# A change to a kernel

A Trainium2 kernel in Tile for eight cores. Each change is traced through the code before it is run; then its result is given, and at the end why.

## The inputs

From the reference program:

~~~python
kernel_name = 'mk_cond_seq_d1_seqx_r2_88543b'
~~~

The reference program's inputs, by name, type and shape, before any split over the cores:

~~~text
x: bfloat16 [4, 1024, 512]
cond_1024: bfloat16 [4, 512]
L0_cond_ln_g: bfloat16 [512]
L0_cond_ln_b: bfloat16 [512]
L0_cond_Wg: bfloat16 [512, 512]
L0_cond_bg: bfloat16 [512]
L0_cond_Wb: bfloat16 [512, 512]
L0_cond_bb: bfloat16 [512]
L0_cond_Wqkv: bfloat16 [1536, 512]
L0_cond_bqkv: bfloat16 [1536]
L0_cond_Wp: bfloat16 [512, 512]
L0_cond_bp: bfloat16 [512]
L0_cond_W1: bfloat16 [2048, 512]
L0_cond_b1: bfloat16 [2048]
L0_cond_W2: bfloat16 [512, 2048]
L0_cond_b2: bfloat16 [512]
~~~

## The kernel

This version passes the check below. Lines that stand in the diff are not repeated here, as marked.

~~~python
import concourse.bass as bass
import concourse.tile as tile
from concourse import mybir
from concourse.libnrt import (
    PhysicalAddress,
    get_dma_mask_from_physical,
    logical_to_physical_core_id,
)
from concourse.masks import make_identity
BF = mybir.dt.bfloat16
F32 = mybir.dt.float32
ACTF = mybir.ActivationFunctionType
# ... lines 13 to 21 stand in the diff
        "cond_1024": (("core_a", "core_b"), None),
    }
def _peer(arm, rank):
    lg = arm.logical - arm.logical % 8 + rank
    phys = logical_to_physical_core_id(lg, arm.node_id_4)
    pa = PhysicalAddress.from_phys(phys, node_id=arm.node_id_4)
    mask = get_dma_mask_from_physical(arm.pa.phys, phys)
# ... lines 29 to 37 stand in the diff
        tc.sbuf_pool(name="work", bufs=2) as wp,
        tc.psum_pool(name="ps_s", bufs=2) as ps_s,
# ... lines 40 to 315 stand in the diff
~~~

## The check

Each version is built for the chip and then run in the instruction-level simulator with its race detector on. The run must end, and the outputs must be finite and agree with the reference within bounds. A version can fail by a data race, a semaphore race, a deadlock, NaN or inf, wrong values, a read of memory that it has not written, or a refusal by the build. The simulator fills memory that was never written with NaN and refuses most reads of bytes that still belong to an earlier tile. Tile gives a tile its slot at its first write; tiles of one tag take their slots in the order in which the code first writes them, while other ready work may be reordered; a deadlock over slots is found when the kernel is built.

## Change 1, to the kernel above

~~~diff
--- before.py
+++ after.py
@@ -13,9 +13,12 @@
 ALU = mybir.AluOpType
 POOL = mybir.EngineType.Pool
 SP = mybir.EngineType.SP
+PE = mybir.EngineType.PE
+ACT = mybir.EngineType.Activation
+DVE = mybir.EngineType.DVE
 EPS = 1e-5
 SHIFT = 64.0
-QTILES = ((0, 3), (3, 1))
+INV = 1.0 / 512.0 ** 0.5
 def input_shard_spec():
     return {
         "x": (("core_a", "core_b"), "hbm", None),
@@ -29,9 +32,6 @@
     return pa.pnc, pa.rid, mask
 def kernel(tc, ins, outs):
     nc = tc.nc
-    x, cond = ins["x"], ins["cond_1024"]
-    out = outs[0]
-    W = lambda n: ins["L0_cond_" + n]
     with (
         tc.sbuf_pool(name="const", bufs=1) as cp,
         tc.sbuf_pool(name="pbuf", bufs=6) as pp,
@@ -40,276 +40,454 @@
         tc.psum_pool(name="ps_o", bufs=1) as ps_o,
         tc.psum_pool(name="ps_m", bufs=1) as ps_m,
     ):
-        KV = [cp.tile([128, 512 + 4 * 132], BF, name=f"kv{g}") for g in range(4)]
-        KVr = [cp.tile([128, 512 + 4 * 132], BF, name=f"kvr{g}") for g in range(4)]
-        rx = [cp.tile([128, 7, 512], BF, name=f"rx{t}") for t in range(4)]
-        yt = [cp.tile([128, 512], BF, name=f"y{t}") for t in range(4)]
+        k = _Kernel()
+        k.tc, k.nc, k.ins, k.out = tc, nc, ins, outs[0]
+        k.cp, k.pp, k.wp, k.ps_s, k.ps_o, k.ps_m = cp, pp, wp, ps_s, ps_o, ps_m
+        k.KV = [[cp.tile([128, 512 + 4 * 132], BF, name=f"kv{s}{g}") for g in range(4)] for s in range(2)]
+        k.rx = [cp.tile([128, 7, 512], BF, name=f"rx{t}") for t in range(3)]
+        k.rx3 = [cp.tile([128, 7, 256], BF, name=f"rx3{t}") for t in range(2)]
+        k.y = [cp.tile([128, 512], BF, name=f"y{t}") for t in range(3)]
+        k.y3 = [cp.tile([128, 256], BF, name=f"y3{t}") for t in range(2)]
         with tc.collective(
             replica_groups=[list(range(8))],
-            shared_outs=[t[:] for t in KVr] + [t[:] for t in rx],
-            sems=8,
+            shared_outs=[t[:] for t in k.KV[1] + k.rx + k.rx3],
+            sems=9,
         ) as cc:
-            _body(tc, ins, out, cc, cp, pp, wp, ps_s, ps_o, ps_m, KV, KVr, rx, yt)
-def _body(tc, ins, out, cc, cp, pp, wp, ps_s, ps_o, ps_m, KV, KVr, rx, yt):
-    nc = tc.nc
-    x, cond = ins["x"], ins["cond_1024"]
-    W = lambda n: ins["L0_cond_" + n]
-    wg = cp.tile([128, 4, 512], BF, name="wg")
-    wb = cp.tile([128, 4, 512], BF, name="wb")
-    wp_n = cp.tile([128, 4, 512], BF, name="wp_n")
-    wq_n = cp.tile([128, 4, 3, 512], BF, name="wq_n")
-    xs = cp.tile([128, 4, 512], BF, name="xs")
-    condb = cp.tile([128, 512], BF, name="condb")
-    vecs = cp.tile([4, 4 * 128 + 384], BF, name="vecs")
-    bpb = cp.tile([128, 512], BF, name="bpb")
-    xr = x[0, :, :].rearrange("(t p) d -> p t d", p=128)
-    wqr = W("Wqkv")[:, :].rearrange("(t p c) d -> p t c d", t=4, c=3)
-    nat = lambda n: W(n)[:, :].rearrange("(t p) d -> p t d", p=128)
-    nc.sync.dma_start(out=condb[:], in_=cond[0:1, :].partition_broadcast(128) if hasattr(cond[0:1, :], "partition_broadcast") else cond[0:1, :].to_broadcast([128, 512]))
-    nc.scalar.dma_start(out=wg[:], in_=nat("Wg"))
-    nc.sync.dma_start(out=xs[:, 0:2, :], in_=xr[:, 0:2, :])
-    nc.sync.dma_start(out=xs[:, 2:4, :], in_=xr[:, 2:4, :])
-    nc.scalar.dma_start(out=wq_n[:, 0, :, :], in_=wqr[:, 0, :, :])
-    for i, n in enumerate(("ln_g", "ln_b", "bg", "bb")):
-        nc.gpsimd.dma_start(out=vecs[:, i * 128:(i + 1) * 128], in_=W(n)[:].rearrange("(t p) -> t p", t=4))
-    nc.gpsimd.dma_start(out=vecs[:, 512:896], in_=W("bqkv")[:].rearrange("(t p) -> t p", t=4))
-    nc.sync.dma_start(out=wb[:], in_=nat("Wb"))
-    for g in range(1, 4):
-        nc.sync.dma_start(out=wq_n[:, g, :, :], in_=wqr[:, g, :, :])
-    nc.sync.dma_start(out=wp_n[:], in_=nat("Wp"))
-    bp1 = W("bp")[:].rearrange("(o d) -> o d", o=1)
-    nc.sync.dma_start(out=bpb[:], in_=bp1.partition_broadcast(128) if hasattr(bp1, "partition_broadcast") else bp1.to_broadcast([128, 512]))
-    ident = cp.tile([128, 128], BF, name="ident")
-    make_identity(nc, ident[:])
-    ident4 = ident[0:4, 0:4]
-    identf = cp.tile([128, 128], F32, name="identf")
-    nc.gpsimd.tensor_copy(out=identf[:], in_=ident[:])
-    onesf = cp.tile([128, 128], F32, name="onesf")
-    nc.gpsimd.memset(onesf[:], 1.0)
-    for g in range(4):
-        vv = KV[g][:, 512:].rearrange("p (t h e) -> p t h e", t=4, h=4)
-        nc.gpsimd.memset(vv[:, :, :, 32:33], 1.0)
-    vps = ps_m.tile([128, 1024], BF, name="vps", tag="m")
-    for i in range(4):
-        nc.tensor.transpose(vps[:, i * 4:(i + 1) * 4], vecs[:, i * 128:(i + 1) * 128], ident4)
-    bq3 = vecs[:, 512:896].rearrange("t (p c) -> t p c", c=3)
-    for c in range(3):
-        nc.tensor.transpose(vps[:, 16 + c * 4:20 + c * 4], bq3[:, :, c], ident4)
-    vT = cp.tile([128, 28], F32, name="vT")
-    nc.vector.tensor_copy(out=vT[:], in_=vps[:, 0:28])
-    lng, lnb, bg, bb = (vT[:, i * 4:(i + 1) * 4] for i in range(4))
-    bq, bv = vT[:, 16:20], vT[:, 24:28]
-    gam = cp.tile([128, 4], F32, name="gam")
-    bet = cp.tile([128, 4], F32, name="bet")
-    for src, dst in ((wg, gam), (wb, bet)):
-        for t in range(4):
-            junk = wp.tile([128, 512], BF, name="junk")
-            nc.vector.scalar_tensor_tensor(
-                out=junk[:], in0=src[:, t, :], scalar=1.0, in1=condb[:],
-                op0=ALU.mult, op1=ALU.mult, accum_out=dst[:, t:t + 1])
-    A = cp.tile([128, 4], F32, name="A")
-    C = cp.tile([128, 4], F32, name="C")
-    Cb = cp.tile([128, 4], BF, name="Cb")
-    nc.vector.tensor_add(out=gam[:], in0=gam[:], in1=bg)
-    nc.vector.tensor_mul(out=A[:], in0=gam[:], in1=lng)
-    nc.vector.tensor_add(out=bet[:], in0=bet[:], in1=bb)
-    nc.vector.tensor_mul(out=C[:], in0=gam[:], in1=lnb)
-    nc.vector.tensor_add(out=C[:], in0=C[:], in1=bet[:])
-    nc.vector.tensor_copy(out=Cb[:], in_=C[:])
-    epst = cp.tile([128, 1], F32, name="epst")
-    nc.vector.memset(epst[:], EPS)
-    mv = cp.tile([128, 4, 2], F32, name="mv")
-    for t in range(4):
-        st = wp.tile([128, 6], F32, name="st")
-        nc.vector.bn_stats(out=st[:], in_=xs[:, t, :])
-        nc.vector.bn_aggr(out=mv[:, t, :], in_=st[:])
-    lnv = cp.tile([128, 4], F32, name="lnv")
-    rstd = cp.tile([128, 4], F32, name="rstd")
-    nc.scalar.activation(lnv[:], mv[:, :, 1], ACTF.Ln, bias=epst[:])
-    nc.scalar.activation(rstd[:], lnv[:], ACTF.Exp, scale=-0.5)
-    xh = cp.tile([128, 4, 512], BF, name="xh")
-    for t in range(4):
-        nc.vector.tensor_scalar(out=xh[:, t, :], in0=xs[:, t, :], scalar1=mv[:, t, 0:1],
-                                scalar2=rstd[:, t:t + 1], op0=ALU.subtract, op1=ALU.mult)
-    hT = cp.tile([128, 4, 512], BF, name="hT")
-    for k in range(4):
-        tp = ps_s.tile([128, 3072], BF, name="tp", tag="s")
-        for t in range(4):
-            nc.tensor.transpose(tp[:, t * 128:(t + 1) * 128], xh[:, t, k * 128:(k + 1) * 128], ident[:])
-        nc.vector.tensor_scalar(out=hT[:, k, :], in0=tp[:, 0:512], scalar1=A[:, k:k + 1],
-                                scalar2=None, op0=ALU.mult)
-    wT = cp.tile([128, 4, 3, 4, 128], BF, name="wT")
-    qT = cp.tile([128, 4, 512], BF, name="qT")
-    qb = cp.tile([128, 4], F32, name="qb")
-    vb = cp.tile([128, 4], F32, name="vb")
-    def make_wT(g):
+            k.cc = cc
+            with tc.manual_schedule(engines={PE, ACT, DVE, POOL}):
+                k.head()
+                k.main()
+class _Kernel:
+    def W(self, n):
+        return self.ins["L0_cond_" + n]
+    def head(self):
+        tc, nc, cp, wp = self.tc, self.nc, self.cp, self.wp
+        W = self.W
+        x, cond = self.ins["x"], self.ins["cond_1024"]
+        wg = cp.tile([128, 4, 512], BF, name="wg")
+        wb = cp.tile([128, 4, 512], BF, name="wb")
+        wp_n = self.wp_n = cp.tile([128, 4, 512], BF, name="wp_n")
+        wq_n = self.wq_n = cp.tile([128, 4, 3, 512], BF, name="wq_n")
+        xs = self.xs = cp.tile([128, 4, 512], BF, name="xs")
+        condb = cp.tile([128, 512], BF, name="condb")
+        vecs = cp.tile([4, 4 * 128 + 384], BF, name="vecs")
+        bpb = self.bpb = cp.tile([128, 512], BF, name="bpb")
+        xr = x[0, :, :].rearrange("(t p) d -> p t d", p=128)
+        wqr = W("Wqkv")[:, :].rearrange("(t p c) d -> p t c d", t=4, c=3)
+        nat = lambda n: W(n)[:, :].rearrange("(t p) d -> p t d", p=128)
+        v4 = lambda n: W(n)[:].rearrange("(t p) -> t p", t=4)
+        nc.scalar.dma_start(out=condb[:], in_=cond[0:1, :].partition_broadcast(128))
+        nc.scalar.dma_start(out=wg[:], in_=nat("Wg"))
+        nc.scalar.dma_start(out=wq_n[:, 0, :, :], in_=wqr[:, 0, :, :])
+        nc.sync.dma_start(out=xs[:, 0:2, :], in_=xr[:, 0:2, :])
+        nc.sync.dma_start(out=xs[:, 2:4, :], in_=xr[:, 2:4, :])
+        for i, n in enumerate(("ln_g", "bg", "ln_b", "bb")):
+            nc.sync.dma_start(out=vecs[:, i * 128:(i + 1) * 128], in_=v4(n))
+        nc.sync.dma_start(out=vecs[:, 512:896], in_=v4("bqkv"))
+        nc.sync.dma_start(out=wb[:], in_=nat("Wb"))
+        for g in range(1, 4):
+            nc.sync.dma_start(out=wq_n[:, g, :, :], in_=wqr[:, g, :, :])
+        nc.sync.dma_start(out=wp_n[:], in_=nat("Wp"))
+        nc.sync.dma_start(out=bpb[:], in_=W("bp")[:].rearrange("(o d) -> o d", o=1).partition_broadcast(128))
+        zer = cp.tile([128, 512], BF, name="zer")
+        nc.vector.memset(zer[:], 0.0)
+        ident = self.ident = cp.tile([128, 128], BF, name="ident")
+        make_identity(nc, ident[:])
+        ident4 = ident[0:4, 0:4]
+        ones1 = self.ones1 = cp.tile([1, 128], BF, name="ones1")
+        nc.vector.memset(ones1[:], 1.0)
+        epst = cp.tile([128, 1], F32, name="epst")
+        nc.vector.memset(epst[:], EPS)
+        for g in range(4):
+            vv = self.KV[0][g][:, 512:].rearrange("p (t h e) -> p t h e", t=4, h=4)
+            nc.vector.memset(vv[:, :, :, 32:33], 1.0)
+        nhalf = self.nhalf = cp.tile([128, 4], F32, name="nhalf")
+        nc.vector.memset(nhalf[:], -0.5)
+        warm = cp.tile([128, 1], F32, name="warm")
+        nc.scalar.activation(warm[:], epst[:], ACTF.Exp)
+        wps = self.ps_o.tile([128, 512], F32, name="wps", tag="o")
+        def busy(n):
+            for _ in range(n):
+                nc.tensor.matmul(wps[:], lhsT=zer[:, 0:128], rhs=zer[:], start=True, stop=True, skip_group_check=True)
+        wT = self.wT = cp.tile([128, 4, 3, 4, 128], BF, name="wT")
+        hT = self.hT = cp.tile([128, 4, 512], BF, name="hT")
+        self.qT = cp.tile([128, 4, 512], BF, name="qT")
+        self.qb = cp.tile([128, 4], F32, name="qb")
+        self.vb = cp.tile([128, 4], F32, name="vb")
+        gam = cp.tile([128, 4], F32, name="gam")
+        bet = cp.tile([128, 4], F32, name="bet")
+        A = self.A = cp.tile([128, 4], F32, name="A")
+        C = self.C = cp.tile([128, 4], F32, name="C")
+        Cb = self.Cb = cp.tile([128, 4], BF, name="Cb")
+        mv = cp.tile([128, 4, 2], F32, name="mv")
+        rstd = cp.tile([128, 4], F32, name="rstd")
+        xh = cp.tile([128, 4, 512], BF, name="xh")
+        gm = cp.tile([128, 8, 512], BF, name="gm")
+        vT = cp.tile([128, 28], F32, name="vT")
+        lng, bg, lnb, bb = (vT[:, i * 4:(i + 1) * 4] for i in range(4))
+        self.bq, self.bv = vT[:, 16:20], vT[:, 24:28]
+        def accum(i, src, dst):
+            jk = wp.tile([128, 512], BF, name="jk", tag="jk")
+            nc.scalar.activation(jk[:], src, ACTF.Copy, accum_out=dst)
+        tw = self.ps_s.tile([128, 3, 1024], BF, name="tw", tag="s")
+        busy(8)
+        for c in (1, 0, 2):
+            for k in range(4):
+                nc.tensor.transpose(tw[:, c, k * 128:(k + 1) * 128], wq_n[:, 0, c, k * 128:(k + 1) * 128], ident[:])
+        vps = self.ps_m.tile([128, 1024], BF, name="vps", tag="m")
+        for i in range(4):
+            nc.tensor.transpose(vps[:, i * 4:(i + 1) * 4], vecs[:, i * 128:(i + 1) * 128], ident4)
+        bq3 = vecs[:, 512:896].rearrange("t (p c) -> t p c", c=3)
         for c in range(3):
-            tp = ps_m.tile([128, 1024], BF, name="wtp", tag="m")
+            nc.tensor.transpose(vps[:, 16 + c * 4:20 + c * 4], bq3[:, :, c], ident4)
+        busy(5)
+        for t in (0, 1):
+            nc.gpsimd.tensor_mul(out=gm[:, t, :], in0=wg[:, t, :], in1=condb[:])
+        for t in range(4):
+            st = wp.tile([128, 6], F32, name="st", tag="st")
+            nc.vector.bn_stats(out=st[:], in_=xs[:, t, :])
+            nc.vector.bn_aggr(out=mv[:, t, :], in_=st[:])
+        ve = cp.tile([128, 4], F32, name="ve")
+        nc.vector.tensor_scalar(out=ve[:], in0=mv[:, :, 1], scalar1=EPS, scalar2=None, op0=ALU.add)
+        nc.gpsimd.tensor_tensor(out=rstd[:], in0=ve[:], in1=nhalf[:], op=ALU.pow)
+        for t in (2, 3):
+            nc.vector.tensor_mul(out=gm[:, t, :], in0=wg[:, t, :], in1=condb[:])
+        nc.vector.tensor_copy(out=vT[:], in_=vps[:, 0:28])
+        for t in range(4):
+            nc.gpsimd.tensor_mul(out=gm[:, 4 + t, :], in0=wb[:, t, :], in1=condb[:])
+        accum(0, gm[:, 0, :], gam[:, 0:1])
+        nc.scalar.activation(wT[:, 0, 1, :, :], tw[:, 1, 0:512], ACTF.Copy)
+        accum(1, gm[:, 1, :], gam[:, 1:2])
+        nc.scalar.activation(wT[:, 0, 0, :, :], tw[:, 0, 0:512], ACTF.Copy)
+        accum(2, gm[:, 2, :], gam[:, 2:3])
+        accum(3, gm[:, 3, :], gam[:, 3:4])
+        nc.scalar.activation(wT[:, 0, 2, :, :], tw[:, 2, 0:512], ACTF.Copy)
+        for t in range(4):
+            nc.vector.tensor_scalar(out=xh[:, t, :], in0=xs[:, t, :], scalar1=mv[:, t, 0:1],
+                                    scalar2=rstd[:, t:t + 1], op0=ALU.subtract, op1=ALU.mult)
+            if t == 2:
+                nc.vector.tensor_add(out=gam[:], in0=gam[:], in1=bg)
+                nc.vector.tensor_mul(out=A[:], in0=gam[:], in1=lng)
+        th = self.ps_s.tile([128, 3, 2, 512], BF, name="th", tag="s")
+        for t in range(4):
             for k in range(4):
-                nc.tensor.transpose(tp[:, k * 128:(k + 1) * 128], wq_n[:, g, c, k * 128:(k + 1) * 128], ident[:])
-            nc.vector.tensor_copy(out=wT[:, g, c, :, :], in_=tp[:, 0:512])
-    def project(g):
-        bps = ps_m.tile([128, 512], F32, name="bps", tag="m")
+                nc.tensor.transpose(th[:, k // 2, k % 2, t * 128:(t + 1) * 128], xh[:, t, k * 128:(k + 1) * 128], ident[:])
+        for k in range(4):
+            if k % 2 == 0:
+                nc.vector.tensor_scalar(out=hT[:, k, :], in0=th[:, k // 2, k % 2, :], scalar1=A[:, k:k + 1],
+                                        scalar2=None, op0=ALU.mult)
+            else:
+                nc.scalar.activation(hT[:, k, :], th[:, k // 2, k % 2, :], ACTF.Copy, scale=A[:, k:k + 1])
+        tv = self.ps_m.tile([128, 2, 512], BF, name="tv", tag="m")
+        for i, c in enumerate((1, 0)):
+            for k in range(4):
+                nc.tensor.transpose(tv[:, i, k * 128:(k + 1) * 128], wq_n[:, 1, c, k * 128:(k + 1) * 128], ident[:])
+        pj = self.ps_s.tile([128, 3, 512], F32, name="pj0", tag="s")
+        for k in range(4):
+            nc.tensor.matmul(pj[:, 0, :], lhsT=wT[:, 0, 1, k, :], rhs=hT[:, k, :], start=(k == 0), stop=(k == 3))
+        for t in range(4):
+            accum(4 + t, gm[:, 4 + t, :], bet[:, t:t + 1])
+        nc.vector.tensor_copy(out=self.KV[0][0][:, 0:512], in_=pj[:, 0, :])
+        for k in range(4):
+            nc.tensor.matmul(pj[:, 1, :], lhsT=wT[:, 0, 0, k, :], rhs=hT[:, k, :], start=(k == 0), stop=(k == 3))
+        nc.vector.tensor_add(out=bet[:], in0=bet[:], in1=bb)
+        nc.vector.tensor_mul(out=C[:], in0=gam[:], in1=lnb)
+        nc.vector.tensor_add(out=C[:], in0=C[:], in1=bet[:])
+        nc.vector.tensor_copy(out=Cb[:], in_=C[:])
+        for i, c in enumerate((1, 0)):
+            nc.scalar.activation(wT[:, 1, c, :, :], tv[:, i, :], ACTF.Copy)
+        b = self.ps_o.tile([128, 512], F32, name="b0", tag="o")
+        self.bias_mm(0, b)
+        nc.vector.tensor_scalar(out=self.qT[:, 0, :], in0=pj[:, 1, :], scalar1=self.qb[:, 0:1], scalar2=None, op0=ALU.add)
+        for t in range(4):
+            for k in range(4):
+                nc.tensor.matmul(pj[:, 2, t * 128:(t + 1) * 128], lhsT=hT[:, k, t * 128:(t + 1) * 128],
+                                 rhs=wT[:, 0, 2, k, :], start=(t == 0 and k == 0), stop=(k == 3), skip_group_check=True)
+        self.v_evac(0, pj[:, 2, :])
+        scr = nc.dram_tensor("ac_scr", [2, 512], F32)
+        self.Abc = cp.tile([128, 512], F32, name="Abc")
+        self.Cbc = cp.tile([128, 512], F32, name="Cbc")
+        for i, (v, dst) in enumerate(((A, self.Abc), (C, self.Cbc))):
+            nc.sync.dma_start(out=scr[i, :].rearrange("(k p) -> p k", p=128), in_=v[:])
+            nc.sync.dma_start(out=dst[:], in_=scr[i:i + 1, :].partition_broadcast(128))
+    def bias_mm(self, g, b):
+        nc = self.nc
         for i, c in enumerate((0, 2)):
             for k in range(4):
-                nc.tensor.matmul(bps[:, i:i + 1], lhsT=wT[:, g, c, k, :], rhs=Cb[:, k:k + 1],
+                nc.tensor.matmul(b[:, i:i + 1], lhsT=self.wT[:, g, c, k, :], rhs=self.Cb[:, k:k + 1],
                                  start=(i == 0 and k == 0), stop=(k == 3), skip_group_check=True)
-        nc.vector.tensor_add(out=qb[:, g:g + 1], in0=bps[:, 0:1], in1=bq[:, g:g + 1])
-        nc.vector.tensor_add(out=vb[:, g:g + 1], in0=bps[:, 1:2], in1=bv[:, g:g + 1])
-        for c in (1, 0):
-            pj = ps_m.tile([128, 512], F32, name="pj", tag="m")
-            for k in range(4):
-                nc.tensor.matmul(pj[:], lhsT=wT[:, g, c, k, :], rhs=hT[:, k, :], start=(k == 0), stop=(k == 3))
-            if c == 0:
-                nc.vector.tensor_scalar(out=qT[:, g, :], in0=pj[:], scalar1=qb[:, g:g + 1], scalar2=None, op0=ALU.add)
+        nc.vector.tensor_add(out=self.qb[:, g:g + 1], in0=b[:, 0:1], in1=self.bq[:, g:g + 1])
+        nc.vector.tensor_scalar(out=self.vb[:, g:g + 1], in0=b[:, 1:2], scalar1=self.bv[:, g:g + 1], scalar2=INV,
+                                op0=ALU.add, op1=ALU.mult)
+    def v_evac(self, g, ps):
+        nc, cc = self.nc, self.cc
+        vv = self.KV[0][g][:, 512:].rearrange("p (t h e) -> p t h e", t=4, h=4)
+        nc.vector.tensor_copy(out=vv[:, :, :, 0:32], in_=ps.rearrange("p (t h e) -> p t h e", t=4, h=4))
+        for arm in self.tc.SwitchCoreId([POOL]):
+            pid, rid, mask = _peer(arm, (arm.logical % 8) ^ 1)
+            cc.remote_dma(self.KV[1][g][:], self.KV[0][g][:], remote_sem=cc.sems[g], pid=pid, routing_id=rid,
+                          dma_engine_mask=mask)
+        cc.wait_inc(cc.sems[g], 16, acquire=[self.KV[1][g][:]])
+    def wT_piece(self, g, c):
+        nc = self.nc
+        m = self.ps_m.tile([128, 1024], BF, name="wtp", tag="m")
+        for k in range(4):
+            nc.tensor.transpose(m[:, k * 128:(k + 1) * 128], self.wq_n[:, g, c, k * 128:(k + 1) * 128], self.ident[:])
+        nc.vector.tensor_copy(out=self.wT[:, g, c, :, :], in_=m[:, 0:512])
+    def wpT_piece(self, c):
+        nc = self.nc
+        m = self.ps_m.tile([128, 1024], BF, name="wptp", tag="m")
+        for d in range(4):
+            nc.tensor.transpose(m[:, d * 128:(d + 1) * 128], self.wp_n[:, d, c * 128:(c + 1) * 128], self.ident[:])
+        nc.vector.tensor_copy(out=self.wpT[:, c, :], in_=m[:, 0:512])
+    def bias_piece(self, g):
+        self.bias_mm(g, self.ps_m.tile([128, 512], F32, name="bps", tag="m"))
+    def proj_pieces(self, g, c):
+        nc, st = self.nc, {}
+        def piece(k):
+            self.open = k < 3
+            if k == 0:
+                st["m"] = self.ps_m.tile([128, 512], F32, name="pj", tag="m")
+            m = st["m"]
+            if c < 2:
+                nc.tensor.matmul(m[:], lhsT=self.wT[:, g, c, k, :], rhs=self.hT[:, k, :], start=(k == 0), stop=(k == 3))
             else:
-                nc.vector.tensor_copy(out=KV[g][:, 0:512], in_=pj[:])
-        pv = ps_m.tile([128, 512], F32, name="pvj", tag="m")
-        for t in range(4):
-            for k in range(4):
-                nc.tensor.matmul(pv[:, t * 128:(t + 1) * 128], lhsT=hT[:, k, t * 128:(t + 1) * 128],
-                                 rhs=wT[:, g, 2, k, :], start=(t == 0 and k == 0), stop=(k == 3), skip_group_check=True)
-        vv = KV[g][:, 512:].rearrange("p (t h e) -> p t h e", t=4, h=4)
-        nc.vector.tensor_copy(out=vv[:, :, :, 0:32], in_=pv[:].rearrange("p (t h e) -> p t h e", t=4, h=4))
-        for arm in tc.SwitchCoreId([POOL]):
-            pid, rid, mask = _peer(arm, (arm.logical % 8) ^ 1)
-            cc.remote_dma(KVr[g][:], KV[g][:], remote_sem=cc.sems[g], pid=pid, routing_id=rid, dma_engine_mask=mask)
-        cc.wait_inc(cc.sems[g], 16, acquire=[KVr[g][:]])
-    o_sb = cp.tile([128, 4, 512], BF, name="o_sb")
-    INV = 1.0 / (512.0 ** 0.5)
-    def fills(ph, g):
-        q0, nq = QTILES[ph]
-        per = 4 // nq if nq < 3 else 1
-        res = []
-        for src in (0, 1):
-            for k0 in range(0, 4, per):
-                for h in range(4):
-                    res.append((g, h, [(src, k0 + i) for i in range(per)]))
-        return res
-    def attention(ph, groups, hook=None):
-        q0, nq = QTILES[ph]
-        wid = nq * 128
-        seq = [f for g in groups for f in fills(ph, g)]
-        opsum = {}
-        first = {}
-        left = {g: sum(len(f[2]) for f in seq if f[0] == g) * nq for g in groups}
-        for i in range(0, len(seq), 3):
-            sl = seq[i:i + 3]
-            s = ps_s.tile([128, 3, 512], F32, name="s", tag="s")
-            for b, (g, h, units) in enumerate(sl):
-                for j, (src, kt) in enumerate(units):
-                    kk = (KV, KVr)[src][g]
-                    nc.tensor.matmul(
-                        s[:, b, j * wid:(j + 1) * wid],
-                        lhsT=kk[32 * h:32 * h + 32, kt * 128:(kt + 1) * 128],
-                        rhs=qT[32 * h:32 * h + 32, g, q0 * 128:q0 * 128 + wid],
-                        start=True, stop=True, tile_position=(32 * h, 0), skip_group_check=True)
-            n = len(sl)
-            used = len(sl[0][2]) * wid
-            p = pp.tile([128, 3, 512], BF, name="p", tag="p")
-            nc.scalar.activation(p[:, 0:n, 0:used], s[:, 0:n, 0:used], ACTF.Exp, bias=nshift[:])
-            for b, (g, h, units) in enumerate(sl):
-                if g not in opsum:
-                    opsum[g] = ps_o.tile([128, 512], F32, name="o", tag="o")
-                    first[g] = True
-                o = opsum[g]
-                for j, (src, kt) in enumerate(units):
-                    kk = (KV, KVr)[src][g]
-                    vv = kk[:, 512:].rearrange("p (t h e) -> p t h e", t=4, h=4)
-                    for q in range(nq):
-                        left[g] -= 1
-                        nc.tensor.matmul(
-                            o[:, q * 132 + h * 33:q * 132 + h * 33 + 33],
-                            lhsT=p[:, b, j * wid + q * 128:j * wid + (q + 1) * 128],
-                            rhs=vv[:, kt, h, :],
-                            start=first[g], stop=(left[g] == 0), skip_group_check=True)
-                        first[g] = False
-                if left[g] == 0:
-                    ov = o[:, 0:nq * 132].rearrange("p (q h e) -> p q h e", q=nq, h=4)
-                    rc = wp.tile([128, 3, 4, 1], F32, name="rc")
-                    nc.vector.reciprocal(out=rc[:, 0:nq], in_=ov[:, :, :, 32:33])
-                    for q in range(nq):
-                        nc.vector.scalar_tensor_tensor(
-                            out=o_sb[:, q0 + q, g * 128:(g + 1) * 128].rearrange("p (h e) -> p h e", h=4),
-                            in0=ov[:, q, :, 0:32], scalar=INV,
-                            in1=rc[:, q].to_broadcast([128, 4, 32]),
-                            op0=ALU.mult, op1=ALU.mult)
-    nshift = cp.tile([128, 1], F32, name="nshift")
-    nc.vector.memset(nshift[:], -SHIFT)
-    wpT = cp.tile([128, 4, 512], BF, name="wpT")
-    def make_wpT():
-        for c in range(4):
-            tp = ps_m.tile([128, 1024], BF, name="wptp", tag="m")
-            for d in range(4):
-                nc.tensor.transpose(tp[:, d * 128:(d + 1) * 128], wp_n[:, d, c * 128:(c + 1) * 128], ident[:])
-            nc.vector.tensor_copy(out=wpT[:, c, :], in_=tp[:, 0:512])
-    Abc = cp.tile([128, 512], F32, name="Abc")
-    Cbc = cp.tile([128, 512], F32, name="Cbc")
-    xb = cp.tile([128, 4, 512], F32, name="xb")
-    def make_tail_consts():
-        for v, dst in ((A, Abc), (C, Cbc)):
-            dps = ps_m.tile([128, 512], F32, name="dps", tag="m")
-            for k in range(4):
-                dg = wp.tile([128, 128], F32, name="dg")
-                nc.gpsimd.tensor_scalar(out=dg[:], in0=identf[:], scalar1=v[:, k:k + 1], scalar2=0.0,
-                                        op0=ALU.mult, op1=ALU.add)
-                nc.tensor.matmul(dps[:, k * 128:(k + 1) * 128], lhsT=onesf[:], rhs=dg[:],
-                                 start=(k == 0), stop=True, skip_group_check=True)
-            nc.vector.tensor_copy(out=dst[:], in_=dps[:])
-        bps = ps_m.tile([128, 512], F32, name="bp_ps", tag="m")
-        for c in range(4):
-            vbb = wp.tile([128, 128], BF, name="vbb")
-            nc.gpsimd.tensor_scalar(out=vbb[:], in0=onesf[:], scalar1=vb[:, c:c + 1], scalar2=INV,
-                                    op0=ALU.mult, op1=ALU.mult)
-            nc.tensor.matmul(bps[:], lhsT=vbb[:], rhs=wpT[:, c, :], start=(c == 0), stop=(c == 3))
-        bpe = cp.tile([128, 512], F32, name="bpe")
-        nc.vector.tensor_add(out=bpe[:], in0=bps[:], in1=bpb[:])
-        for t in range(4):
-            nc.gpsimd.tensor_add(out=xb[:, t, :], in0=xs[:, t, :], in1=bpe[:])
-    def finish(t):
-        tp = ps_m.tile([128, 1024], BF, name="otp", tag="m")
-        for c in range(4):
-            nc.tensor.transpose(tp[:, c * 128:(c + 1) * 128], o_sb[:, t, c * 128:(c + 1) * 128], ident[:])
-        oT = wp.tile([128, 512], BF, name="oT")
-        nc.vector.tensor_copy(out=oT[:], in_=tp[:, 0:512])
-        pr = ps_m.tile([128, 512], F32, name="pr", tag="m")
-        for c in range(4):
-            nc.tensor.matmul(pr[:], lhsT=oT[:, c * 128:(c + 1) * 128], rhs=wpT[:, c, :], start=(c == 0), stop=(c == 3))
-        h1 = wp.tile([128, 512], F32, name="h1")
-        nc.vector.tensor_add(out=h1[:], in0=pr[:], in1=xb[:, t, :])
-        st = wp.tile([128, 6], F32, name="st2")
-        mv2 = wp.tile([128, 2], F32, name="mv2")
-        nc.vector.bn_stats(out=st[:], in_=h1[:])
+                for j in range(4):
+                    nc.tensor.matmul(m[:, k * 128:(k + 1) * 128], lhsT=self.hT[:, j, k * 128:(k + 1) * 128],
+                                     rhs=self.wT[:, g, 2, j, :], start=(k == 0 and j == 0), stop=(j == 3),
+                                     skip_group_check=True)
+            if k == 3:
+                if c == 0:
+                    nc.vector.tensor_scalar(out=self.qT[:, g, :], in0=m[:], scalar1=self.qb[:, g:g + 1],
+                                            scalar2=None, op0=ALU.add)
+                elif c == 1:
+                    nc.vector.tensor_copy(out=self.KV[0][g][:, 0:512], in_=m[:])
+                else:
+                    self.v_evac(g, m[:])
+        return [lambda k=k: piece(k) for k in range(4)]
+    def oT_piece(self, g):
+        nc = self.nc
+        m = self.ps_m.tile([128, 1024], BF, name="otp", tag="m")
+        for t in range(3):
+            nc.tensor.transpose(m[:, t * 128:(t + 1) * 128], self.o_sb[:, t, g * 128:(g + 1) * 128], self.ident[:])
+        nc.vector.tensor_scalar(out=self.oT[:, g, 0:384], in0=m[:, 0:384], scalar1=INV, scalar2=self.vb[:, g:g + 1],
+                                op0=ALU.mult, op1=ALU.add)
+    def out_pieces(self, t):
+        nc, wp, st = self.nc, self.wp, {}
+        def a(half):
+            self.open = not half
+            if not half:
+                st["m"] = self.ps_m.tile([128, 512], F32, name="pr", tag="m")
+            for c in (0, 1) if not half else (2, 3):
+                nc.tensor.matmul(st["m"][:], lhsT=self.oT[:, c, t * 128:(t + 1) * 128], rhs=self.wpT[:, c, :],
+                                 start=(c == 0), stop=(c == 3))
+            if half:
+                h1 = wp.tile([128, 512], F32, name="h1", tag="h1")
+                nc.vector.tensor_add(out=h1[:], in0=st["m"][:], in1=self.xb[:, t, :])
+                self.norm2(h1[:], t)
+        return [lambda: a(0), lambda: a(1)]
+    def norm2(self, h1, t):
+        nc, wp = self.nc, self.wp
+        st = wp.tile([128, 6], F32, name="st2", tag="st2")
+        mv2 = wp.tile([128, 2], F32, name="mv2", tag="mv2")
+        r2 = wp.tile([128, 1], F32, name="r2", tag="r2")
+        u = wp.tile([128, 512], F32, name="u", tag="u")
+        hc = wp.tile([128, 512], F32, name="hc", tag="hc")
+        nc.vector.bn_stats(out=st[:], in_=h1)
         nc.vector.bn_aggr(out=mv2[:], in_=st[:])
-        l2 = wp.tile([128, 1], F32, name="l2")
-        r2 = wp.tile([128, 1], F32, name="r2")
-        nc.scalar.activation(l2[:], mv2[:, 1:2], ACTF.Ln, bias=epst[:])
-        nc.scalar.activation(r2[:], l2[:], ACTF.Exp, scale=-0.5)
-        u = wp.tile([128, 512], F32, name="u")
-        nc.vector.tensor_scalar(out=u[:], in0=h1[:], scalar1=mv2[:, 0:1], scalar2=r2[:], op0=ALU.subtract, op1=ALU.mult)
-        hc = wp.tile([128, 512], F32, name="hc")
-        nc.gpsimd.tensor_add(out=hc[:], in0=h1[:], in1=Cbc[:])
-        nc.vector.tensor_mul(out=u[:], in0=u[:], in1=Abc[:])
-        nc.vector.tensor_add(out=yt[t][:], in0=u[:], in1=hc[:])
-        nc.sync.dma_start(out=out[0, t * 128:(t + 1) * 128, :], in_=yt[t][:])
-        ov = out[:, :, :].rearrange("b (s t p) d -> p (b s) t d", s=2, t=4)
-        for arm in tc.SwitchCoreId([POOL, SP]):
+        nc.gpsimd.tensor_add(out=hc[:], in0=h1, in1=self.Cbc[:])
+        nc.vector.tensor_scalar(out=r2[:], in0=mv2[:, 1:2], scalar1=EPS, scalar2=None, op0=ALU.add)
+        nc.gpsimd.tensor_tensor(out=r2[:], in0=r2[:], in1=self.nhalf[:, 0:1], op=ALU.pow)
+        nc.vector.scalar_tensor_tensor(out=u[:], in0=h1, scalar=mv2[:, 0:1], in1=self.Abc[:],
+                                       op0=ALU.subtract, op1=ALU.mult)
+        nc.vector.scalar_tensor_tensor(out=self.y[t][:], in0=u[:], scalar=r2[:], in1=hc[:], op0=ALU.mult, op1=ALU.add)
+        nc.sync.dma_start(out=self.out[0, t * 128:(t + 1) * 128, :], in_=self.y[t][:])
+        self.to_rank0([(self.rx[t], self.y[t], self.cc.sems[4 + t], t, slice(0, 512))])
+    def to_rank0(self, parts):
+        nc, cc = self.nc, self.cc
+        ov = self.out[:, :, :].rearrange("b (s t p) d -> p (b s) t d", s=2, t=4)
+        for arm in self.tc.SwitchCoreId([POOL, SP]):
             r = arm.logical % 8
             if r:
                 pid, rid, mask = _peer(arm, 0)
-                cc.remote_dma(rx[t][:, r - 1, :], yt[t][:], remote_sem=cc.sems[4 + t], pid=pid, routing_id=rid,
-                              dma_engine_mask=mask)
+                for rx, y, sem, t, cols in parts:
+                    cc.remote_dma(rx[:, r - 1, :], y[:], remote_sem=sem, pid=pid, routing_id=rid, dma_engine_mask=mask)
             else:
                 total = sum(_peer(arm, k)[2].bit_count() for k in range(1, 8))
-                cc.wait_inc(cc.sems[4 + t], total, acquire=[rx[t][:]])
-                nc.sync.dma_start(out=ov[:, 1:8, t, :], in_=rx[t][:])
-    for g in range(4):
-        make_wT(g)
-        project(g)
-    make_wpT()
-    make_tail_consts()
-    attention(0, range(4))
-    for t in range(3):
-        finish(t)
-    attention(1, range(4))
-    finish(3)
+                for rx, y, sem, t, cols in parts:
+                    cc.wait_inc(sem, total, acquire=[rx[:]])
+                    nc.sync.dma_start(out=ov[:, 1:8, t, cols], in_=rx[:])
+    def slots(self):
+        res = []
+        p0 = [(0, g, h, [(s, kt)]) for g in range(4) for s in (0, 1) for kt in range(4) for h in range(4)]
+        p1 = [(1, g, h, [(s, kt) for kt in range(4)]) for g in range(4) for s in (0, 1) for h in range(4)]
+        for p in (p0, p1):
+            res += [p[i:i + 3] for i in range(0, len(p), 3)]
+        return res
+    def qk(self, sl):
+        nc = self.nc
+        s = self.ps_s.tile([128, 3, 512], F32, name="s", tag="s")
+        wid = (384, 128)[sl[0][0]]
+        for b, (ph, g, h, units) in enumerate(sl):
+            for j, (src, kt) in enumerate(units):
+                nc.tensor.matmul(
+                    s[:, b, j * wid:(j + 1) * wid],
+                    lhsT=self.KV[src][g][32 * h:32 * h + 32, kt * 128:(kt + 1) * 128],
+                    rhs=self.qT[32 * h:32 * h + 32, g, 384 * ph:384 * ph + wid],
+                    start=True, stop=True, tile_position=(32 * h, 0), skip_group_check=True)
+        p = self.pp.tile([128, 3, 512], BF, name="p", tag="p")
+        n, used = len(sl), wid * len(sl[0][3])
+        nc.scalar.activation(p[:, 0:n, 0:used], s[:, 0:n, 0:used], ACTF.Exp, bias=-SHIFT)
+        return [(f, p, b) for b, f in enumerate(sl)]
+    def pv(self, f, p, b):
+        nc = self.nc
+        ph, g, h, units = f
+        nq = (3, 1)[ph]
+        key = (ph, g)
+        if key not in self.left:
+            self.left[key] = 32 * nq
+            if ph == 0 or g in (0, 3):
+                self.o = self.ps_o.tile([128, 512], F32, name="o", tag="o")
+                self.fresh = True
+        base = 0 if ph == 0 or g == 3 else g * 132
+        vv = lambda src: self.KV[src][g][:, 512:].rearrange("p (t h e) -> p t h e", t=4, h=4)
+        for j, (src, kt) in enumerate(units):
+            for q in range(nq):
+                self.left[key] -= 1
+                c0 = base + q * 132 + h * 33
+                nc.tensor.matmul(self.o[:, c0:c0 + 33],
+                                 lhsT=p[:, b, j * 128 * nq + q * 128:j * 128 * nq + (q + 1) * 128],
+                                 rhs=vv(src)[:, kt, h, :], start=self.fresh, stop=(self.left[key] == 0),
+                                 skip_group_check=True)
+                self.fresh = False
+        if self.left[key] == 0:
+            self.normalize(ph, g, base)
+            return True
+        return False
+    def normalize(self, ph, g, base):
+        nc, wp = self.nc, self.wp
+        q0, nq = ((0, 3), (3, 1))[ph]
+        oc = wp.tile([128, 3, 4, 33], F32, name="oc", tag="oc")
+        rc = self.rc[:, q0:q0 + nq, g, :, :]
+        osb = self.o_sb[:, q0:q0 + nq, g * 128:(g + 1) * 128].rearrange("p q (h e) -> p q h e", h=4)
+        ov = self.o[:, base:base + nq * 132].rearrange("p (q h e) -> p q h e", q=nq, h=4)
+        if ph == 0:
+            nc.vector.tensor_copy(out=oc[:, 0:nq], in_=ov)
+            nc.vector.reciprocal(out=rc, in_=oc[:, 0:nq, :, 32:33])
+            nc.gpsimd.tensor_mul(out=osb, in0=oc[:, 0:nq, :, 0:32], in1=rc.to_broadcast([128, nq, 4, 32]))
+        else:
+            nc.vector.reciprocal(out=rc, in_=ov[:, :, :, 32:33])
+            nc.vector.tensor_mul(out=osb, in0=ov[:, :, :, 0:32], in1=rc.to_broadcast([128, nq, 4, 32]))
+    def main(self):
+        nc, cp = self.nc, self.cp
+        self.left = {}
+        self.o_sb = cp.tile([128, 4, 512], BF, name="o_sb")
+        self.oT = cp.tile([128, 4, 512], BF, name="oT")
+        self.rc = cp.tile([128, 4, 4, 4, 1], F32, name="rc")
+        self.wpT = cp.tile([128, 4, 512], BF, name="wpT")
+        self.xb = cp.tile([128, 3, 512], F32, name="xb")
+        slots = self.slots()
+        n = len(slots)
+        chain, single = [], []
+        self.open = False
+        put = lambda i, f: single.append((i, f))
+        run = [lambda: self.wT_piece(1, 2), lambda: self.bias_piece(1)]
+        for g in (1, 2, 3):
+            if g > 1:
+                run += [lambda g=g, c=c: self.wT_piece(g, c) for c in (1, 0, 2)]
+                run += [lambda g=g: self.bias_piece(g)]
+            for c in (1, 0, 2):
+                run += self.proj_pieces(g, c)
+        for i, f in enumerate(run):
+            chain.append((i * 31 // len(run), f))
+        put(15, lambda: self.oT_piece(0))
+        put(26, lambda: self.oT_piece(1))
+        put(37, lambda: self.oT_piece(2))
+        for c in range(4):
+            put(32 + 2 * c, lambda c=c: self.wpT_piece(c))
+        def xb():
+            for t in range(3):
+                nc.gpsimd.tensor_add(out=self.xb[:, t, :], in0=self.xs[:, t, :], in1=self.bpb[:])
+        put(13, xb)
+        put(24, self.tail_rows)
+        put(47, lambda: self.oT_piece(3))
+        for t in range(3):
+            for j, f in enumerate(self.out_pieces(t)):
+                chain.append((48 + 2 * t + j, f))
+        single.sort(key=lambda e: e[0])
+        queue, hold = [], None
+        for i in range(n):
+            new = self.qk(slots[i])
+            hold = None
+            while queue and queue[0][3] <= i - 2:
+                f, p, b, _ = queue[0]
+                if hold is not None and f[:2] != hold:
+                    break
+                queue.pop(0)
+                if self.pv(f, p, b) and f[0] == 0:
+                    hold = f[:2]
+            queue += [(f, p, b, i) for f, p, b in new]
+            while True:
+                q = chain if self.open or not single or single[0][0] > i else single
+                if not q or q[0][0] > i:
+                    break
+                q.pop(0)[1]()
+        assert not chain and not single
+        self.tail(queue)
+    def tail_rows(self):
+        nc, cp = self.nc, self.cp
+        r = cp.tile([1, 512], F32, name="bc_r")
+        self.bc_hi = cp.tile([1, 512], BF, name="bc_hi")
+        self.bc_lo = cp.tile([1, 512], BF, name="bc_lo")
+        nc.vector.tensor_add(out=r[:], in0=self.Cbc[0:1, :], in1=self.bpb[0:1, :])
+        nc.vector.tensor_copy(out=self.bc_hi[:], in_=r[:])
+        nc.vector.tensor_sub(out=self.bc_lo[:], in0=r[:], in1=self.bc_hi[:])
+    def tail(self, queue):
+        nc, wp = self.nc, self.wp
+        oT = self.oT
+        def tr(ps, g):
+            nc.tensor.transpose(ps, self.o_sb[:, 3, g * 128:(g + 1) * 128], self.ident[:])
+            nc.vector.tensor_scalar(out=oT[:, g, 384:512], in0=ps, scalar1=INV, scalar2=self.vb[:, g:g + 1],
+                                    op0=ALU.mult, op1=ALU.add)
+        def pr(ps, g):
+            nc.tensor.matmul(ps, lhsT=oT[:, g, 384:512], rhs=self.wpT[:, g, :], start=False, stop=(g == 3))
+        last = queue[-1][3]
+        while queue and queue[0][3] < last:
+            f, p, b, _ = queue.pop(0)
+            self.pv(f, p, b)
+        t3 = self.ps_s.tile([128, 3, 512], F32, name="t3", tag="s")
+        tb = self.ps_m.tile([128, 1024], BF, name="tb", tag="m")
+        ha, hb = t3[:, 0, :], t3[:, 1, :]
+        for g in range(3):
+            tr(tb[:, g * 128:(g + 1) * 128], g)
+        nc.tensor.matmul(ha, lhsT=self.ident[:], rhs=self.xs[:, 3, :], start=True, stop=False)
+        nc.tensor.matmul(hb, lhsT=self.ident[:], rhs=self.xs[:, 3, :], start=True, stop=False)
+        nc.tensor.matmul(ha, lhsT=self.ones1[:], rhs=self.bpb[0:1, :], start=False, stop=False)
+        nc.tensor.matmul(hb, lhsT=self.ones1[:], rhs=self.bc_hi[:], start=False, stop=False)
+        nc.tensor.matmul(hb, lhsT=self.ones1[:], rhs=self.bc_lo[:], start=False, stop=False)
+        while queue:
+            f, p, b, _ = queue.pop(0)
+            self.pv(f, p, b)
+        for g in range(3):
+            pr(ha, g)
+            pr(hb, g)
+        tr(tb[:, 384:512], 3)
+        pr(ha, 3)
+        pr(hb, 3)
+        st = wp.tile([128, 6], F32, name="st2", tag="st2")
+        mv2 = wp.tile([128, 2], F32, name="mv2", tag="mv2")
+        r2 = wp.tile([128, 1], F32, name="r2", tag="r2")
+        u = wp.tile([128, 512], F32, name="u", tag="u")
+        nc.vector.bn_stats(out=st[:], in_=ha)
+        nc.vector.bn_aggr(out=mv2[:], in_=st[:])
+        nc.vector.tensor_scalar(out=r2[:], in0=mv2[:, 1:2], scalar1=EPS, scalar2=None, op0=ALU.add)
+        nc.gpsimd.tensor_tensor(out=r2[:], in0=r2[:], in1=self.nhalf[:, 0:1], op=ALU.pow)
+        nc.vector.scalar_tensor_tensor(out=u[:], in0=ha, scalar=mv2[:, 0:1], in1=self.Abc[:],
+                                       op0=ALU.subtract, op1=ALU.mult)
+        for j in range(2):
+            cs = slice(j * 256, (j + 1) * 256)
+            nc.vector.scalar_tensor_tensor(out=self.y3[j][:], in0=u[:, cs], scalar=r2[:], in1=hb[:, cs],
+                                           op0=ALU.mult, op1=ALU.add)
+            nc.sync.dma_start(out=self.out[0, 384:512, cs], in_=self.y3[j][:])
+        self.to_rank0([(self.rx3[j], self.y3[j], self.cc.sems[7 + j], 3, slice(j * 256, (j + 1) * 256))
+                       for j in range(2)])
~~~

### Trace

1. The diff, hunk by hunk.
 - Constants: PE, ACT and DVE engine names are added. QTILES goes, and INV = 1/sqrt(512) moves to module level.
 - `kernel`: own and received KV become `KV[0]` and `KV[1]`. `rx` and `y` drop to three, with `rx3`/`y3` as 256-column halves. The semaphores become 9. Four engines enter `manual_schedule`.
 - `head`: loads, transposes, LN1, gamma/beta, the group 0 projection, and A and C broadcast through DRAM `ac_scr`.
 - Pieces: tag "m" work is sliced between attention slots. `qk`/`pv` use tags "s", "p" and "o".
 - `norm2`, `to_rank0`, `tail`: output, sends to rank 0, and the last query tile.

2. PSUM space. `ps_s` has 2 buffers of [128,3,512] F32, which is 6144 B or three banks each, so 6 banks. `tw` (3×1024 BF), `th` (3×2×512 BF), `pj0` and `t3` are also 6144 B. `ps_o` takes 1 and `ps_m` takes 1. The sum is 8 of 8. SBUF comes to about 144 KB of const, 18 KB of `p` and 17 KB of work, well under the usable 208 KiB.

3. Does fixed order over tag slots deadlock in the head? "s": `tw` takes slot 0 and `th` slot 1. `pj0` needs `tw` released, and its last reader, the copy into `wT[:, 0, 2]`, comes earlier in the code. "m": `vps` is read by the `vT` copy before `tv` is written. "o": `wps` has its last `busy(5)` before `b0`. Every dependency points backward, so it closes.

4. Does a "single" piece claim tag "m" while a projection is half done? Pieces set `self.open = k < 3`, and the queue choice is `chain if self.open or not single ...`. While open, only the chain can run. `out_pieces` sets `open` the same way. Slots: 128 items give 43 and 32 items give 11, so n = 54. The last chain entry is 48+4+1 = 53, so the final assert holds and "m" is closed before `tb`.

5. Are K, q and V of group g in the code before `qk` needs them? `run` holds 2+12+16+16 = 46 entries at `i*31//46`. Group 1 ends at entry 13, slot 8; its first item, 32, is in slot 10. Group 2 ends at entry 29, slot 19; item 64 is in slot 21. Group 3 ends at entry 45, slot 30; item 96 is in slot 32. `wT` of group 1, c = 1 and 0, comes from `tv`, and c = 2 from the first chain entry. Each V also issues the send and `wait_inc(..., 16, acquire=KV[1][g])` before any s = 1 item. No unwritten read.

6. The `pv` counts. Phase 0: 32 items × 3 q = 96 = `32 * nq`. Phase 1: 8 items × 4 kt = 32. Slot 10 mixes groups 0 and 1. When group 0 finishes, `hold` stops the next group until the next i, after `normalize` is in the code. `p` lives from i to i+2 or i+3, at most four tiles live plus the new one, within bufs=6.

7. Phase 1 shares one "o" bank among groups 0 to 2 at bases 0, 132 and 264, ending at 396. Only the first matmul has `start`. The Trainium skill's PSUM page lets later groups at disjoint columns open without it, since their bits are clear and they overwrite. Group 3 takes a new tile after group 2's `normalize`. Correct.

8. Bank collision: `th` k=0 is read by VectorE and k=1 by ScalarE, both in bank 0. Reads also collide, but Tile serializes same-bank pairs of two engines within a tensor. `qk` writes one head, hence one row tile, per bank.

9. Are the `o_sb` readers placed after its writers? Group 0 ends in slot 10 and is consumed at i=12; `oT_piece(0)` is at 15. Group 1: 23 against 26. Group 2: 33 against 37. Group 3: slot 42, i=44, against 47. `out_pieces` starts at 48, after `wpT` at 32 to 38 and `xb` at 13.

10. Arithmetic. The old form added `vb*INV` through Wp to the bias and scaled o by INV. Now `vb` holds (b+bv)*INV and `oT = o^T*INV + vb`; this is equal. `norm2` gives (h1-mean)*A*r2 + h1 + C. In the tail `ha` = x+bp+proj and `hb` = that plus C, with C+bp split into `bc_hi` and `bc_lo`. They use separate banks, each with its own `start`. The vector order `ln_g, bg, ln_b, bb` matches the slices of `vT`.

11. Operands. `scalar_tensor_tensor` with `hb` takes `u` from SBUF, so one PSUM input. GpSimd reads `oc`, `gm`, `ve`, `h1` and `r2`, all SBUF. `bias=-SHIFT` replaces the `nshift` tile; the skill's ScalarE page allows immediate scale and bias. Whether the builder takes that float directly, and `pow` on GpSimd, cannot be settled from the printed lines.

12. `ac_scr`: a write `scr[i]` and then a broadcast read on the sync queue. Queue order does not order them; the DMA page asks for a wait on the first one's semaphore. Is that wait made? Tile records RAW dependencies per instruction, but the printed code does not show whether a bare `nc.dram_tensor` is covered as a pool tile is. The strided write makes 4-byte descriptors: slow, in bounds (512 values per row). This stays an open risk, not a finding.

13. Semaphores and cross-core waits. sems 0–3 carry KV, 4–6 y, 7–8 the halves: 9, one tile each, each waited on once. Each core sends group g before it waits for g. Rank 0 waits for y from the others, and of them only rank 1 needs its KV, which was sent earlier. Each `rx` is read only after its full total.

14. Tail: slot 53 holds the last two group 3 items. Group 2 ended at item 23, slot 50, drained before `tr` of groups 0 to 2. `tr(tb[:, 384:512], 3)` follows the final `pv`. `y3[j]` covers columns j*256 to j*256+255, matching `cols` and `rx3`.

15. Weighing: schedule, counts, banks and algebra all close. The riskiest new access is the read of `ac_scr` after its write, which rests on Tile's dependency tracking, then the float bias. No certain fault was found, so a pass is forecast, with the race and a build refusal as the remaining risks.

Verdict before the run: it passes the check (chance of passing: 68 in 100).

### Result

The version passed the check.

## Why change 1 passed

A near version deadlocked:

~~~text
concourse.bass_interp.DeadlockException: Deadlock detected!
Tile otp_1707 (needed by I-1708, InstMatmult from kernel.py::271) is waiting for a slot of tag 'm' of pool 'ps_m' (bufs=1); all of that tag's slots are held by pj_1689.
If the tiles on a line above must be live at the same time, raise bufs= for their tag or give some of them another tag.
Core 0, ins I-1709, InstMatmult from kernel.py::271 deadlocked waiting for instruction I-1708, InstMatmult from kernel.py::271 to start in instruction I-1709
Core 0, ins I-1710, InstMatmult from kernel.py::271 deadlocked waiting for instruction I-1708, InstMatmult from kernel.py::271 to start in instruction I-1710
[cut]
~~~

From that version to this one:

~~~diff
--- before.py
+++ after.py
@@ -246,4 +246,5 @@
         nc, st = self.nc, {}
         def piece(k):
+            self.open = k < 3
             if k == 0:
                 st["m"] = self.ps_m.tile([128, 512], F32, name="pj", tag="m")
@@ -275,4 +276,5 @@
         nc, wp, st = self.nc, self.wp, {}
         def a(half):
+            self.open = not half
             if not half:
                 st["m"] = self.ps_m.tile([128, 512], F32, name="pr", tag="m")
@@ -387,6 +389,7 @@
         slots = self.slots()
         n = len(slots)
-        at = {}
-        put = lambda i, f: at.setdefault(i, []).append(f)
+        chain, single = [], []
+        self.open = False
+        put = lambda i, f: single.append((i, f))
         run = [lambda: self.wT_piece(1, 2), lambda: self.bias_piece(1)]
         for g in (1, 2, 3):
@@ -397,5 +400,5 @@
                 run += self.proj_pieces(g, c)
         for i, f in enumerate(run):
-            put(i * 31 // len(run), f)
+            chain.append((i * 31 // len(run), f))
         put(15, lambda: self.oT_piece(0))
         put(26, lambda: self.oT_piece(1))
@@ -411,5 +414,6 @@
         for t in range(3):
             for j, f in enumerate(self.out_pieces(t)):
-                put(48 + 2 * t + j, f)
+                chain.append((48 + 2 * t + j, f))
+        single.sort(key=lambda e: e[0])
         queue, hold = [], None
         for i in range(n):
@@ -424,6 +428,10 @@
                     hold = f[:2]
             queue += [(f, p, b, i) for f, p, b in new]
-            for fn in at.get(i, ()):
-                fn()
+            while True:
+                q = chain if self.open or not single or single[0][0] > i else single
+                if not q or q[0][0] > i:
+                    break
+                q.pop(0)[1]()
+        assert not chain and not single
         self.tail(queue)
     def tail_rows(self):
~~~

The place most likely to break is tag "m" of `ps_m`, which the message gives as bufs=1. `proj_pieces` and `out_pieces` hold one tile of that tag across several lambdas, and these lambdas are spread over attention slots. If any other piece that first writes an "m" tile is placed between two of them, its tile waits for the slot while the open tile's remaining matmuls stand later in the fixed PE order.

The near version did this. It filed everything in `at` under a slot number and ran `for fn in at.get(i, ())`. There `oT_piece` could run between two pieces of one projection, and the message shows it: `otp_1707` waits for tag 'm', "all of that tag's slots are held by pj_1689". I-1709 and I-1710 wait behind I-1708.

The passing version sets `self.open = k < 3` and `self.open = not half`, and selects `chain if self.open or not single or single[0][0] > i else single`. While a tile is open only its own chain can continue. A single piece that is due waits, in a later slot if necessary, until the last piece has placed the evacuation. With 46 run entries, entry 22 falls in slot 14 and entry 23 in slot 15, so at `put(15, ...)` an open projection is a real case.

On a chip. No chip run of this version is shown, and a pass in the simulator leaves that open.

The trace in hindsight. The forecast was right. Step 4 decided it, and it named the guard that the near version lacks.

Step 2 put `ps_m` at one bank without adding that this single slot is what makes step 4 necessary.

Step 6 gives a loose bound: "at most four tiles live plus the new one". Before the drain at slot i the queue can hold items of i-3, i-2 and i-1, and the new tile makes four in all; bufs=6 still suffices.

Step 14 holds: item 23 is in slot 43+7 = 50, and its `pv` runs at i=52, inside `main`, before the `tr` calls of the tail.

Step 11 is false in one name: GpSimd does not read `gm`. It writes `gm` from `wg`, `wb` and `condb`, and ScalarE reads it in `accum`; these are SBUF tiles too, so the step's conclusion stands.

The result settles step 11's doubts over the float bias and `pow`, and step 12's over `ac_scr`, for the checker only; both rested on unseen builder behaviour.

To carry over. When work that holds a one-slot PSUM tile is split into pieces and interleaved under a fixed engine order, check that no other piece of that tag can be placed between its first write and its last read.
